# A change to a kernel

A Trainium2 kernel in Tile for eight cores. Each change is traced through the code before it is run; then its result is given, and at the end why.

## The inputs

From the reference program:

~~~python
kernel_name = 'mk_adj_resnorm_d1_adj_512_66fe6e'
~~~

The reference program's inputs, by name, type and shape, before any split over the cores:

~~~text
x: bfloat16 [128, 128, 512]
adj: bfloat16 [128, 128, 128]
L0_gnn_W1: bfloat16 [1024, 512]
L0_gnn_b1: bfloat16 [1024]
L0_gnn_gamma: bfloat16 [1024]
L0_gnn_beta: bfloat16 [1024]
L0_gnn_W2: bfloat16 [512, 1024]
L0_gnn_b2: bfloat16 [512]
~~~

## The kernel

This version passes the check below.

~~~python
import numpy as np
from concourse import bass, mybir
from concourse.libnrt import PhysicalAddress, get_dma_mask_from_physical, logical_to_physical_core_id
N_CORES = 8
G = 16
C = 128
D = 512
HID = 1024
HT = HID // 128
DK = D // 128
GROUPS = [2] * 7 + [1, 1]
SENDS = [(2 * k, 2, 0, 512) for k in range(5)] + [(g, 1, 0, 512) for g in range(10, 15)] + [
    (15, 1, 0, 256), (15, 1, 256, 256)]
N_DRAM = 4
EPS = 1e-5
FLT_MIN = 1.1754943508222875e-38
def input_shard_spec():
    m = ("core_a", "core_b", "hbm")
    return {
        "x": (m, None, None),
        "adj": (m, None, None),
        "L0_gnn_W2": (m, None),
    }
def kernel(tc, ins, outs):
    nc = tc.nc
    bf = mybir.dt.bfloat16
    f32 = mybir.dt.float32
    AF = mybir.ActivationFunctionType
    OP = mybir.AluOpType
    AX = mybir.AxisListType
    ET = mybir.EngineType
    x, adj = ins["x"], ins["adj"]
    w1, w2 = ins["L0_gnn_W1"], ins["L0_gnn_W2"]
    b1, b2 = ins["L0_gnn_b1"], ins["L0_gnn_b2"]
    gamma, beta = ins["L0_gnn_gamma"], ins["L0_gnn_beta"]
    out = outs[0]
    recv_dram = [nc.dram_tensor(f"recv_d{k}", (7, SENDS[k][1], C, D), bf) for k in range(N_DRAM)]
    from contextlib import ExitStack
    with ExitStack() as es:
        P = lambda name, bufs=1: es.enter_context(tc.sbuf_pool(name=name, bufs=bufs))
        const = P("const")
        recvp = P("recvp")
        ap_ = P("ap", 2)
        axp = P("axp", 2)
        rtp = P("rtp", 2)
        r2p = P("r2p", 2)
        xpp = P("xpp", 2)
        tp = P("tp", 3)
        zp = P("zp", 3)
        resp = P("resp", 3)
        smp = P("smp", 3)
        PS = lambda name, bufs: es.enter_context(tc.psum_pool(name=name, bufs=bufs))
        ps_u = PS("ps_u", 2)
        ps_z = PS("ps_z", 2)
        ps_y = PS("ps_y", 1)
        ps_p = PS("ps_p", 2)
        ps_s = PS("ps_s", 1)
        recv = [None] * N_DRAM + [
            recvp.tile([128, 7, SENDS[k][1], SENDS[k][3]], bf, name=f"recv{k}") for k in range(N_DRAM, len(SENDS))
        ]
        xt = const.tile([128, G, D], bf, name="xt")
        adjt = const.tile([128, 4, 512], bf, name="adjt")
        wb = const.tile([128, 4, 128], bf, name="wb")
        w1n = const.tile([128, 8, 512], bf, name="w1n")
        w1T = const.tile([128, 8, 4, 128], bf, name="w1T")
        w2n = const.tile([64, HID], bf, name="w2n")
        vecs = const.tile([24, 128], bf, name="vecs")
        vcol = const.tile([128, 24], f32, name="vcol")
        vcolb = const.tile([128, 24], bf, name="vcolb")
        b2n = const.tile([128, D], bf, name="b2n")
        b2h = const.tile([128, D], bf, name="b2h")
        gall = const.tile([128, 8, 576], bf, name="gall")
        ident = const.tile([128, 128], bf, name="ident")
        ident2 = const.tile([128, 128], bf, name="ident2")
        ones = const.tile([128, 128], bf, name="ones")
        ind = const.tile([128, 4], bf, name="ind")
        epst = const.tile([128, 1], f32, name="epst")
        AT = const.tile([128, G, 128], bf, name="AT")
        def load_adj(q):
            nc.sync.dma_start(out=adjt[:, q, :], in_=adj[4 * q:4 * q + 4].rearrange("g (p i) e -> (g p) (i e)", i=4))
        def load_wb(q0, q1):
            src = adj[:, 0, :].rearrange("(q g) e -> g q e", g=4)[:, q0:q1, :].unsqueeze(1).to_broadcast(
                [4, 32, q1 - q0, 128])
            nc.sync.dma_start(out=wb[:, q0:q1, :], in_=src)
        def load_w1(c):
            nc.sync.dma_start(out=w1n[:, 2 * c:2 * c + 2, :],
                              in_=w1[256 * c:256 * c + 256, :].rearrange("(t p) d -> p t d", p=128))
        def load_x(eng, g0, n):
            eng.dma_start(out=xt[:, g0:g0 + n, :], in_=x[g0:g0 + n].rearrange("g c d -> c g d"))
        es2 = ExitStack()
        es2.enter_context(tc.manual_schedule())
        load_adj(0)
        load_wb(0, 1)
        load_w1(0)
        load_x(nc.sync, 0, 2)
        load_w1(1)
        nc.sync.dma_start(out=w2n[:], in_=w2[:, :])
        load_w1(2)
        load_w1(3)
        load_x(nc.sync, 2, 2)
        load_adj(1)
        load_wb(1, 2)
        nc.sync.dma_start(out=b2n[:], in_=b2[:].unsqueeze(0).to_broadcast([128, D]))
        for q in (2, 3):
            load_adj(q)
            load_wb(q, q + 1)
        nc.vector.memset(ones[:], 1.0)
        nc.gpsimd.affine_select(
            out=ident[:], in_=ones[:], compare_op=OP.is_equal, fill=0.0, base=0,
            pattern=[[-1, 128]], channel_multiplier=1)
        nc.vector.memset(epst[:], EPS)
        for i, v in enumerate((b1, gamma, beta)):
            nc.gpsimd.dma_start(out=vecs[8 * i:8 * i + 8, :], in_=v[:].rearrange("(t p) -> t p", p=128))
        nc.gpsimd.affine_select(
            out=ident2[:], in_=ones[:], compare_op=OP.is_equal, fill=0.0, base=0,
            pattern=[[-1, 128]], channel_multiplier=1)
        nc.gpsimd.tensor_scalar(out=ident2[:], in0=ident2[:], scalar1=2.0, scalar2=None, op0=OP.mult)
        nc.vector.memset(ind[:], 0.0)
        for g in range(4):
            nc.vector.memset(ind[32 * g:32 * g + 32, g:g + 1], 1.0)
        warm = smp.tile([128, 1], f32, name="warm")
        nc.scalar.activation(warm[:], epst[:], AF.Sqrt)
        groups = [list(range(8))]
        shared = [gall[:]] + [r[:] for r in recv if r is not None] + [r[:] for r in recv_dram]
        n_steps = len(GROUPS)
        starts = [sum(GROUPS[:k]) for k in range(n_steps)]
        with tc.collective(replica_groups=groups, shared_outs=shared, sems=1 + len(SENDS)) as cc:
            def a_pre(q):
                H = ap_.tile([128, 4, 128], bf, name="H")
                a = adjt[:, q, :].rearrange("k (i e) -> k i e", i=4)
                nc.vector.tensor_scalar(out=H[:], in0=a, scalar1=0.0, scalar2=None, op0=OP.not_equal)
                prod = ap_.tile([128, 4, 128], bf, name="prod")
                dsum = smp.tile([128, 4], f32, name="dsum")
                for i in range(4):
                    nc.vector.scalar_tensor_tensor(out=prod[:, i, :], in0=a[:, i, :], scalar=0.0, in1=wb[:, q, :],
                                                   op0=OP.not_equal, op1=OP.mult, accum_out=dsum[:, i:i + 1])
                dn = smp.tile([128, 4], f32, name="dn")
                nc.vector.tensor_scalar(out=dn[:], in0=dsum[:], scalar1=FLT_MIN, scalar2=None, op0=OP.max)
                nc.vector.reciprocal(dn[:], dn[:])
                nc.vector.scalar_tensor_tensor(out=dn[:], in0=dsum[:], scalar=0.0, in1=dn[:],
                                               op0=OP.is_gt, op1=OP.mult)
                Hd = ap_.tile([128, 4, 128], bf, name="Hd")
                for i in range(4):
                    nc.vector.tensor_scalar(out=Hd[:, i, :], in0=H[:, i, :], scalar1=dn[:, i:i + 1], scalar2=None,
                                            op0=OP.mult)
                return H, Hd
            def a_t1(H):
                pdeg = ps_s.tile([128, 4], f32, name="sp")
                for i in range(4):
                    nc.tensor.matmul(pdeg[:], lhsT=H[:, i, :], rhs=ind[:], start=(i == 0), stop=(i == 3))
                bi = smp.tile([128, 4], f32, name="bi")
                nc.vector.tensor_scalar(out=bi[:], in0=pdeg[:], scalar1=1.0, scalar2=None, op0=OP.max)
                nc.vector.reciprocal(bi[:], bi[:])
                pT = ps_p.tile([128, 2, 4, 128], bf, name="pp")
                for i in range(4):
                    nc.tensor.transpose(pT[:, 0, i, :], H[:, i, :], ident[:])
                htb = ap_.tile([128, 512], bf, name="htb")
                nc.scalar.copy(htb[:].rearrange("e (k i) -> e i k", i=4), pT[:, 0])
                return pT, htb, bi
            def a_t2(Hd, pT, bi, halves=1):
                for i in range(4):
                    nc.tensor.transpose(pT[:, 1, i, :], Hd[:, i, :], ident[:])
                hts = ap_.tile([128, 512], bf, name="hts")
                w = 4 // halves
                for h in range(halves):
                    gsl = slice(h * w, h * w + w)
                    nc.vector.tensor_tensor(
                        out=hts[:].rearrange("e (g p i) -> e i g p", g=4, i=4)[:, :, gsl],
                        in0=pT[:, 1].rearrange("e i (g p) -> e i g p", g=4)[:, :, gsl],
                        in1=bi[:, gsl].unsqueeze(1).unsqueeze(3).to_broadcast([128, 4, w, 32]), op=OP.mult)
                return hts
            def a_s(q, htb, hts, g0=0, g1=4):
                pS = ps_p.tile([128, g1 - g0, 128], f32, name="pp")
                for g in range(g0, g1):
                    cs = slice(128 * g, 128 * g + 128)
                    nc.tensor.matmul(pS[:, g - g0, :], lhsT=htb[:, cs], rhs=hts[:, cs], start=True, stop=True)
                nc.scalar.copy(AT[:, 4 * q + g0:4 * q + g1, :], pS[:])
            def w1_chunk(c, pool, name, engs):
                pw = pool.tile([128, 2, 4, 128], bf, name=name)
                for t in range(2):
                    for dk in range(DK):
                        nc.tensor.transpose(pw[:, t, dk, :], w1n[:, 2 * c + t, dk * 128:(dk + 1) * 128], ident[:])
                if engs == "a":
                    nc.scalar.copy(w1T[:, 2 * c:2 * c + 2], pw[:])
                else:
                    nc.vector.tensor_copy(w1T[:, 2 * c:2 * c + 2], pw[:])
            def build_ax(g0, n, engs):
                ax = axp.tile([128, DK, n, 128], bf, name="ax")
                for j in range(n):
                    px = ps_p.tile([128, DK, 128], f32, name="pp")
                    for dk in range(DK):
                        nc.tensor.matmul(px[:, dk, :], lhsT=xt[:, g0 + j, dk * 128:(dk + 1) * 128],
                                         rhs=AT[:, g0 + j, :], start=True, stop=True)
                    if engs[j] == "a":
                        nc.scalar.copy(ax[:, :, j, :], px[:])
                    else:
                        nc.vector.tensor_copy(ax[:, :, j, :], px[:])
                return ax
            H, Hd = a_pre(0)
            pT, htb, bi = a_t1(H)
            w1_chunk(0, ps_u, "pu", "a")
            hts = a_t2(Hd, pT, bi, 2)
            pv = ps_s.tile([128, 24], f32, name="sp")
            nc.tensor.matmul(pv[:], lhsT=vecs[:], rhs=ident[:24, :24], start=True, stop=True)
            nc.vector.tensor_copy(vcol[:], pv[:])
            nc.vector.tensor_copy(vcolb[:], pv[:])
            pg = ps_y.tile([128, 8, 64], bf, name="py")
            for t in range(HT):
                nc.tensor.transpose(pg[:, t, :], w2n[:, t * 128:(t + 1) * 128], ident[:64, :64])
            w2T = const.tile([128, 8, 64], bf, name="w2T")
            nc.vector.tensor_copy(w2T[:], pg[:])
            a_s(0, htb, hts, 0, 2)
            wg = const.tile([128, 8, 64], f32, name="wg")
            nc.gpsimd.tensor_tensor(out=wg[:], in0=w2T[:],
                                    in1=vcol[:, 8:16].unsqueeze(2).to_broadcast([128, 8, 64]), op=OP.mult)
            ax = build_ax(0, GROUPS[0], "va")
            w1_chunk(1, ps_u, "pu", "v")
            def w2_mid():
                pb = ps_s.tile([128, 2, 64], f32, name="sp")
                for m in range(2):
                    for t in range(HT):
                        nc.tensor.matmul(pb[:, m, :],
                                         lhsT=vcolb[:, 8 * (m + 1) + t:8 * (m + 1) + t + 1].to_broadcast([128, 128]),
                                         rhs=w2T[:, t, :], start=(t == 0), stop=(t == HT - 1))
                gs = const.tile([128, 576], bf, name="gs")
                mean = const.tile([128, 64], f32, name="mean")
                nc.vector.tensor_scalar(out=mean[:], in0=pb[:, 0, :], scalar1=1.0 / HID, scalar2=None, op0=OP.mult)
                nc.vector.tensor_tensor(out=gs[:, 0:512].rearrange("p (t o) -> p t o", t=8), in0=wg[:],
                                        in1=mean[:].unsqueeze(1).to_broadcast([128, 8, 64]), op=OP.subtract)
                nc.vector.tensor_copy(gs[:, 512:576], pb[:, 1, :])
                inc = cc.remote_dma_broadcast_einops(
                    gall[:], gs[:], remote_sem=cc.sems[0], repeat="R p f -> S p R f")
                for g in range(4, G, 4):
                    load_x(nc.gpsimd, g, 4)
                nc.gpsimd.tensor_scalar(out=b2h[:], in0=b2n[:], scalar1=0.5, scalar2=None, op0=OP.mult)
                return inc
            def layer1(k, n, ax, hooks, rT, r2):
                for t in range(HT):
                    pu = ps_u.tile([128, n * 128], f32, name="pu")
                    for dk in range(DK):
                        nc.tensor.matmul(pu[:], lhsT=w1T[:, t, dk, :],
                                         rhs=ax[:, dk].rearrange("p a b -> p (a b)"),
                                         start=(dk == 0), stop=(dk == DK - 1))
                    nc.scalar.activation(rT[:, t, :], pu[:], AF.Relu, bias=vcol[:, t:t + 1], scale=1.0)
                    if t in hooks:
                        hooks[t]()
                return rT, r2
            def trees_pool(n, rT):
                sl = r2p.tile([128, 2, 2, n * 128], bf, name="sl")
                if n > 1:
                    s1 = r2p.tile([128, 4, n * 128], bf, name="s1")
                    nc.gpsimd.tensor_tensor(out=s1[:], in0=rT[:, 0:4, :], in1=rT[:, 4:8, :], op=OP.add)
                    nc.gpsimd.tensor_tensor(out=sl[:, 0], in0=s1[:, 0:2, :], in1=s1[:, 2:4, :], op=OP.add)
                return sl
            def squares(rT, r2, hs=(0, 1)):
                for h in hs:
                    nc.scalar.activation(r2[:, 4 * h:4 * h + 4, :], rT[:, 4 * h:4 * h + 4, :], AF.Square)
            def trees(n, r2, sl):
                l1 = r2p.tile([128, 4, n * 128], bf, name="l1")
                nc.vector.tensor_tensor(out=l1[:], in0=r2[:, 0:4, :], in1=r2[:, 4:8, :], op=OP.add)
                nc.vector.tensor_tensor(out=sl[:, 1], in0=l1[:, 0:2, :], in1=l1[:, 2:4, :], op=OP.add)
            class Stats:
                def __init__(self, k, rT, sl, r2=None):
                    n = GROUPS[k]
                    st = ps_s.tile([128, 2, n], f32, name="sp")
                    for j in range(n):
                        cs = slice(j * 128, (j + 1) * 128)
                        for m, (full, part) in enumerate(((rT if n == 1 else None, 0), (r2, 1))):
                            src, cnt = (full, HT) if full is not None else (sl[:, part], 2)
                            for t in range(cnt):
                                nc.tensor.matmul(st[:, m, j:j + 1], lhsT=src[:, t, cs], rhs=ones[:, 0:1],
                                                 start=(t == 0), stop=(t == cnt - 1))
                    ss = smp.tile([128, 2, n], f32, name="ss")
                    nc.vector.tensor_scalar(out=ss[:], in0=st[:], scalar1=1.0 / HID, scalar2=None, op0=OP.mult)
                    self.var = var = smp.tile([128, n], f32, name="var")
                    nc.vector.tensor_tensor(out=var[:], in0=ss[:, 0, :], in1=ss[:, 0, :], op=OP.mult)
                    nc.vector.tensor_tensor(out=var[:], in0=ss[:, 1, :], in1=var[:], op=OP.subtract)
                    nc.vector.tensor_scalar(out=var[:], in0=var[:], scalar1=0.0, scalar2=EPS, op0=OP.max, op1=OP.add)
                    self.rstd = smp.tile([128, n], f32, name="rstd")
                def root(self):
                    nc.scalar.activation(self.var[:], self.var[:], AF.Sqrt)
                def recip(self):
                    nc.vector.reciprocal(self.rstd[:], self.var[:])
            def stats(k, rT, sl):
                st = Stats(k, rT, sl)
                st.root()
                st.recip()
                return st.rstd
            def z_mm(pz, rT, j, hooks):
                cs = slice(j * 128, (j + 1) * 128)
                for t in range(HT):
                    nc.tensor.matmul(pz[:], lhsT=rT[:, t, cs], rhs=gall[:, :, t * 64:(t + 1) * 64],
                                     start=(t == 0), stop=(t == HT - 1))
                    if (j, t) in hooks:
                        hooks[(j, t)]()
            def z_out(p, pz, rstd, j):
                zs = zp.tile([128, 8, 64], bf, name="zs")
                nc.vector.scalar_tensor_tensor(
                    out=zs[:], in0=pz[:].rearrange("p (a b) -> p a b", b=64), scalar=rstd[:, j:j + 1],
                    in1=gall[:, :, 512:576], op0=OP.mult, op1=OP.add)
                p.zss.append(zs)
            def layer2a(k, rT, rstd, p, hooks):
                for j in range(GROUPS[k]):
                    pz = ps_z.tile([128, D], f32, name="pz")
                    z_mm(pz, rT, j, hooks)
                    z_out(p, pz, rstd, j)
            class LastGraph:
                h = 256
                def __init__(self, k):
                    g, h = starts[k], self.h
                    self.g = g
                    self.pys = [ps_y.tile([128, h], f32, name="py"), ps_s.tile([128, h], f32, name="sp")]
                    for i in range(2):
                        cs = slice(i * h, i * h + h)
                        nc.tensor.matmul(self.pys[i][:], lhsT=AT[:, g, :], rhs=gall[:, 4 * i:4 * i + 4, 512:576],
                                         start=True, stop=False)
                        nc.tensor.matmul(self.pys[i][:], lhsT=ident2[:], rhs=xt[:, g, cs], start=False, stop=False)
                        nc.tensor.matmul(self.pys[i][:], lhsT=ones[0:1, :], rhs=b2n[0:1, cs], start=False, stop=False)
                def out(self, pz, rstd):
                    h, pys = self.h, self.pys
                    zs = zp.tile([128, D], bf, name="zs")
                    nc.vector.tensor_scalar(out=zs[:, 0:h], in0=pz[:, 0:h], scalar1=rstd[:], scalar2=None, op0=OP.mult)
                    nc.scalar.activation(zs[:, h:D], pz[:, h:D], AF.Copy, scale=rstd[:])
                    bs = smp.tile([128, 2, 6], f32, name="bs2")
                    for i in range(2):
                        nc.tensor.matmul(pys[i][:], lhsT=AT[:, self.g, :], rhs=zs[:, i * h:i * h + h],
                                         start=False, stop=True)
                        nc.vector.bn_stats(out=bs[:, i, :], in_=pys[i][:])
                    mv = smp.tile([128, 2], f32, name="mvl")
                    nc.vector.bn_aggr(out=mv[:], in_=bs[:])
                    sd = smp.tile([128, 1], f32, name="sd")
                    nc.scalar.activation(sd[:], mv[:, 1:2], AF.Sqrt, bias=epst[:])
                    nc.vector.reciprocal(sd[:], sd[:])
                    nm = smp.tile([128, 1], f32, name="nm")
                    nc.vector.scalar_tensor_tensor(out=nm[:], in0=mv[:, 0:1], scalar=-1.0, in1=sd[:],
                                                   op0=OP.mult, op1=OP.mult)
                    res = [resp.tile([128, 1, h], bf, name=f"resh{i}", bufs=1) for i in range(2)]
                    nc.vector.tensor_scalar(out=res[0][:, 0, :], in0=pys[0][:], scalar1=sd[:], scalar2=nm[:],
                                            op0=OP.mult, op1=OP.add)
                    nc.scalar.activation(res[1][:, 0, :], pys[1][:], AF.Identity, bias=nm[:], scale=sd[:])
                    send(len(SENDS) - 2, res[0][:])
                    send(len(SENDS) - 1, res[1][:])
            class L2b:
                def __init__(self, k):
                    self.k, self.g0, self.n = k, starts[k], GROUPS[k]
                    self.single = (self.g0 >= 10)
                    self.zss, self.xps, self.ts = [], [], []
                    self.mv = smp.tile([128, self.n, 2], f32, name="mv")
                def y(self, j):
                    py = ps_y.tile([128, D], f32, name="py")
                    nc.tensor.matmul(py[:], lhsT=AT[:, self.g0 + j, :], rhs=self.zss[j][:].rearrange("p a b -> p (a b)"),
                                     start=True, stop=True)
                    tt = tp.tile([128, D], f32, name="tt")
                    nc.vector.scalar_tensor_tensor(out=tt[:], in0=self.xps[j][:], scalar=2.0, in1=py[:],
                                                   op0=OP.mult, op1=OP.add)
                    bs = smp.tile([128, 6], f32, name="bs")
                    nc.vector.bn_stats(out=bs[:], in_=tt[:])
                    nc.vector.bn_aggr(out=self.mv[:, j, :], in_=bs[:])
                    self.ts.append(tt)
                def xp(self):
                    for j in range(self.n):
                        xp = xpp.tile([128, D], f32, name=f"xp{j}")
                        nc.gpsimd.tensor_tensor(out=xp[:], in0=xt[:, self.g0 + j, :], in1=b2h[:], op=OP.add)
                        self.xps.append(xp)
                def root(self, j):
                    self.sd = smp.tile([128, 1], f32, name="sd")
                    nc.scalar.activation(self.sd[:], self.mv[:, j, 1:2], AF.Sqrt, bias=epst[:])
                def res(self, j):
                    nc.vector.reciprocal(self.sd[:], self.sd[:])
                    res = resp.tile([128, 1, D], bf, name="res1", bufs=2)
                    nc.vector.tensor_scalar(out=res[:, 0, :], in0=self.ts[j][:], scalar1=self.mv[:, j, 0:1],
                                            scalar2=self.sd[:], op0=OP.subtract, op1=OP.mult)
                    send(self.g0 + j - 5, res[:])
                def fin(self, j=None):
                    j0, n, idx = (j, 1, self.g0 + j - 5) if self.single else (0, self.n, self.k)
                    sd = smp.tile([128, n], f32, name="sd")
                    nc.scalar.activation(sd[:], self.mv[:, j0:j0 + n, 1], AF.Sqrt, bias=epst[:])
                    nc.vector.reciprocal(sd[:], sd[:])
                    nm = smp.tile([128, n], f32, name="nm")
                    nc.vector.scalar_tensor_tensor(out=nm[:], in0=self.mv[:, j0:j0 + n, 0], scalar=-1.0, in1=sd[:],
                                                   op0=OP.mult, op1=OP.mult)
                    res = resp.tile([128, n, D], bf, name="res")
                    for j in range(n):
                        nc.scalar.activation(res[:, j, :], self.ts[j0 + j][:], AF.Identity, bias=nm[:, j:j + 1],
                                             scale=sd[:, j:j + 1])
                    send(idx, res[:])
            def send(k, res):
                g0, n, c0, w = SENDS[k]
                sem = cc.sems[1 + k]
                by_rank = out[:, :, c0:c0 + w].rearrange("(r g) c d -> r g c d", g=G)[:, g0:g0 + n]
                for arm in tc.SwitchCoreId([ET.Pool, ET.SP], n=512):
                    rank = arm.logical % 8
                    base = arm.logical - rank
                    node = arm.node_id_4
                    p0 = logical_to_physical_core_id(base, node)
                    if rank != 0:
                        tgt = PhysicalAddress.from_phys(p0, node_id=node)
                        dst = recv[k][:, rank - 1] if recv[k] is not None else \
                            recv_dram[k][rank - 1].rearrange("n c d -> c n d")
                        cc.remote_dma(dst, res, remote_sem=sem, pid=tgt.pnc, routing_id=tgt.rid,
                                      dma_engine_mask=get_dma_mask_from_physical(arm.pa.phys, p0))
                    else:
                        total = sum(
                            bin(get_dma_mask_from_physical(logical_to_physical_core_id(base + r, node), p0)).count("1")
                            for r in range(1, 8))
                        nc.sync.dma_start(out=by_rank[0].rearrange("n c d -> c n d"), in_=res)
                        src = recv[k][:] if recv[k] is not None else recv_dram[k][:]
                        cc.wait_inc(sem, total, acquire=[src])
                        if recv[k] is not None and n == 1:
                            nc.sync.dma_start(out=by_rank[1:8, 0].rearrange("r c d -> c r d"), in_=recv[k][:, :, 0, :])
                        else:
                            for r in range(1, 8):
                                if recv[k] is not None:
                                    nc.sync.dma_start(out=by_rank[r].rearrange("n c d -> c n d"), in_=recv[k][:, r - 1])
                                else:
                                    nc.sync.dma_start(out=by_rank[r], in_=recv_dram[k][r - 1])
            state = {}
            inc = w2_mid()
            es2.close()
            tc.no_sync_barrier()
            prev, pend = None, None
            last = n_steps - 1
            def add(hk, key, fn):
                old = hk.get(key)
                hk[key] = (lambda: (old(), fn())) if old else fn
            def pre(q):
                state["H"] = a_pre(q)
            def tr(q):
                H, Hd = state["H"]
                pT, htb, bi = a_t1(H)
                state["hh"] = (htb, a_t2(Hd, pT, bi))
            for k in range(7):
                n = GROUPS[k]
                hk = {}
                nxt = L2b(k - 1) if k > 0 else None
                if k == 0:
                    add(hk, 0, lambda: w1_chunk(2, ps_z, "pz", "a"))
                    add(hk, 2, lambda: w1_chunk(3, ps_z, "pz", "v"))
                    add(hk, 4, lambda: a_s(0, htb, hts, 2, 4))
                else:
                    add(hk, 1, nxt.xp)
                if pend is not None:
                    add(hk, 0, lambda p=pend: p.y(0))
                    add(hk, 2, lambda p=pend: p.y(1))
                    add(hk, 7, lambda p=pend: p.fin())
                if k in (0, 2, 4):
                    add(hk, 5, lambda q=k // 2 + 1: pre(q))
                if k == 1:
                    add(hk, 1, lambda: tr(1))
                    add(hk, 6, lambda: a_s(1, *state["hh"]))
                if k in (3, 5):
                    add(hk, 3, lambda q=(k + 1) // 2: a_s(q, *state["hh"]))
                rT = rtp.tile([128, HT, n * 128], bf, name="rT")
                r2 = r2p.tile([128, HT, n * 128], bf, name="r2")
                layer1(k, n, ax, hk, rT, r2)
                if k == 0:
                    cc.wait_inc(cc.sems[0], inc, acquire=[gall[:]])
                if prev is not None:
                    rstd = stats(k - 1, *prev)
                ax = build_ax(starts[k + 1], GROUPS[k + 1], "vv")
                squares(rT, r2)
                sl = trees_pool(n, rT)
                hz = {}
                if k in (2, 4):
                    add(hz, (0, 3), lambda q=k // 2 + 1: tr(q))
                if prev is None:
                    trees(n, r2, sl)
                else:
                    add(hz, (1, 2), lambda: trees(n, r2, sl))
                    layer2a(k - 1, prev[0], rstd, nxt, hz)
                    pend = nxt
                prev = (rT, sl)
            tc.no_sync_barrier()
            with tc.manual_schedule():
                p5, p6, p7 = pend, L2b(6), L2b(7)
                p6.xp()
                p7.xp()
                rT6, sl6 = prev
                rT7 = rtp.tile([128, HT, 128], bf, name="rT")
                r27 = r2p.tile([128, HT, 128], bf, name="r2")
                hk = {}
                add(hk, 0, lambda: p5.y(0))
                add(hk, 3, lambda: p5.y(1))
                add(hk, 6, lambda: p5.root(0))
                layer1(7, 1, ax, hk, rT7, r27)
                p5.res(0)
                p5.root(1)
                st6 = Stats(6, rT6, sl6)
                st6.root()
                ax8 = build_ax(15, 1, "v")
                p5.res(1)
                st6.recip()
                squares(rT7, r27)
                pz = ps_z.tile([128, D], f32, name="pz")
                z_mm(pz, rT6, 0, {})
                z_out(p6, pz, st6.rstd, 0)
                sl7 = trees_pool(1, rT7)
                trees(1, r27, sl7)
                pz = ps_z.tile([128, D], f32, name="pz")
                hz = {}
                add(hz, (1, 3), lambda: (p6.y(0), p6.root(0)))
                add(hz, (1, 5), lambda: state.update(st7=Stats(7, rT7, sl7)))
                z_mm(pz, rT6, 1, hz)
                st7 = state["st7"]
                st7.root()
                z_out(p6, pz, st6.rstd, 1)
                p6.res(0)
                st7.recip()
                pz = ps_z.tile([128, D], f32, name="pz")
                z_mm(pz, rT7, 0, {(0, 3): lambda: (p6.y(1), p6.root(1))})
                p6.res(1)
                z_out(p7, pz, st7.rstd, 0)
                rT8 = rtp.tile([128, HT, 128], bf, name="rT")
                r28 = r2p.tile([128, HT, 128], bf, name="r2")
                hk = {}
                add(hk, 4, lambda: p7.y(0))
                add(hk, 5, lambda: squares(rT8, r28, (0,)))
                layer1(8, 1, ax8, hk, rT8, r28)
                squares(rT8, r28, (1,))
                p7.root(0)
                p7.res(0)
                pz = ps_z.tile([128, D], f32, name="pz")
                hz = {}
                def mid():
                    st8 = Stats(8, rT8, None, r28)
                    st8.root()
                    st8.recip()
                    state["st8"] = st8
                    state["lg"] = LastGraph(8)
                add(hz, (0, 5), mid)
                z_mm(pz, rT8, 0, hz)
                state["lg"].out(pz, state["st8"].rstd)
~~~

## The check

Each version is built for the chip and then run in the instruction-level simulator with its race detector on. The run must end, and the outputs must be finite and agree with the reference within bounds. A version can fail by a data race, a semaphore race, a deadlock, NaN or inf, wrong values, a read of memory that it has not written, or a refusal by the build. The simulator fills memory that was never written with NaN and refuses most reads of bytes that still belong to an earlier tile. Tile gives a tile its slot at its first write; tiles of one tag take their slots in the order in which the code first writes them, while other ready work may be reordered; a deadlock over slots is found when the kernel is built.

## Change 1, to the kernel above

~~~diff
--- before.py
+++ after.py
@@ -306,21 +306,30 @@
                     z_out(p, pz, rstd, j)
             class LastGraph:
                 h = 256
-                def __init__(self, k):
-                    g, h = starts[k], self.h
-                    self.g = g
-                    self.pys = [ps_y.tile([128, h], f32, name="py"), ps_s.tile([128, h], f32, name="sp")]
+                def __init__(self, k, rT):
+                    self.g, self.rT = starts[k], rT
+                    self.pzs = [ps_z.tile([128, self.h], f32, name="pz") for _ in range(2)]
+                def z(self, i, hooks):
+                    for t in range(HT):
+                        nc.tensor.matmul(self.pzs[i][:], lhsT=self.rT[:, t, :],
+                                         rhs=gall[:, 4 * i:4 * i + 4, t * 64:(t + 1) * 64],
+                                         start=(t == 0), stop=(t == HT - 1))
+                        if t in hooks:
+                            hooks[t]()
+                def pre(self):
+                    g, h = self.g, self.h
+                    self.pys = [ps_y.tile([128, h], f32, name="py"), ps_p.tile([128, h], f32, name="pp")]
                     for i in range(2):
                         cs = slice(i * h, i * h + h)
                         nc.tensor.matmul(self.pys[i][:], lhsT=AT[:, g, :], rhs=gall[:, 4 * i:4 * i + 4, 512:576],
                                          start=True, stop=False)
                         nc.tensor.matmul(self.pys[i][:], lhsT=ident2[:], rhs=xt[:, g, cs], start=False, stop=False)
                         nc.tensor.matmul(self.pys[i][:], lhsT=ones[0:1, :], rhs=b2n[0:1, cs], start=False, stop=False)
-                def out(self, pz, rstd):
-                    h, pys = self.h, self.pys
+                def out(self, rstd):
+                    h, pys, pzs = self.h, self.pys, self.pzs
                     zs = zp.tile([128, D], bf, name="zs")
-                    nc.vector.tensor_scalar(out=zs[:, 0:h], in0=pz[:, 0:h], scalar1=rstd[:], scalar2=None, op0=OP.mult)
-                    nc.scalar.activation(zs[:, h:D], pz[:, h:D], AF.Copy, scale=rstd[:])
+                    nc.vector.tensor_scalar(out=zs[:, 0:h], in0=pzs[0][:], scalar1=rstd[:], scalar2=None, op0=OP.mult)
+                    nc.scalar.activation(zs[:, h:D], pzs[1][:], AF.Copy, scale=rstd[:])
                     bs = smp.tile([128, 2, 6], f32, name="bs2")
                     for i in range(2):
                         nc.tensor.matmul(pys[i][:], lhsT=AT[:, self.g, :], rhs=zs[:, i * h:i * h + h],
@@ -335,9 +344,9 @@
                     nc.vector.scalar_tensor_tensor(out=nm[:], in0=mv[:, 0:1], scalar=-1.0, in1=sd[:],
                                                    op0=OP.mult, op1=OP.mult)
                     res = [resp.tile([128, 1, h], bf, name=f"resh{i}", bufs=1) for i in range(2)]
-                    nc.vector.tensor_scalar(out=res[0][:, 0, :], in0=pys[0][:], scalar1=sd[:], scalar2=nm[:],
-                                            op0=OP.mult, op1=OP.add)
                     nc.scalar.activation(res[1][:, 0, :], pys[1][:], AF.Identity, bias=nm[:], scale=sd[:])
+                    nc.vector.tensor_scalar(out=res[0][:, 0, :], in0=pys[0][:], scalar1=mv[:, 0:1], scalar2=sd[:],
+                                            op0=OP.subtract, op1=OP.mult)
                     send(len(SENDS) - 2, res[0][:])
                     send(len(SENDS) - 1, res[1][:])
             class L2b:
@@ -362,14 +371,36 @@
                         xp = xpp.tile([128, D], f32, name=f"xp{j}")
                         nc.gpsimd.tensor_tensor(out=xp[:], in0=xt[:, self.g0 + j, :], in1=b2h[:], op=OP.add)
                         self.xps.append(xp)
+                def xpa(self, j):
+                    g = self.g0 + j
+                    pa = ps_s.tile([128, 1], f32, name="sp")
+                    nc.tensor.matmul(pa[:], lhsT=AT[:, g, :], rhs=ones[:, 0:1], start=True, stop=True)
+                    ah = smp.tile([128, 1], f32, name="ah")
+                    nc.vector.tensor_scalar(out=ah[:], in0=pa[:], scalar1=0.5, scalar2=None, op0=OP.mult)
+                    ab = xpp.tile([128, 8, 64], f32, name="ab", bufs=1)
+                    nc.gpsimd.tensor_scalar(out=ab[:], in0=gall[:, :, 512:576], scalar1=ah[:], scalar2=None, op0=OP.mult)
+                    xp = xpp.tile([128, D], f32, name=f"xpa{g}", bufs=1)
+                    nc.gpsimd.tensor_tensor(out=xp[:], in0=xt[:, g, :], in1=b2h[:], op=OP.add)
+                    nc.gpsimd.tensor_tensor(out=xp[:], in0=xp[:], in1=ab[:].rearrange("p a b -> p (a b)"), op=OP.add)
+                    self.xps.append(xp)
+                def z_act(self, pz, rstd, j):
+                    zs = zp.tile([128, 8, 64], bf, name="zs")
+                    nc.scalar.activation(zs[:].rearrange("p a b -> p (a b)"), pz[:], AF.Copy, scale=rstd[:, j:j + 1])
+                    self.zss.append(zs)
                 def root(self, j):
                     self.sd = smp.tile([128, 1], f32, name="sd")
                     nc.scalar.activation(self.sd[:], self.mv[:, j, 1:2], AF.Sqrt, bias=epst[:])
-                def res(self, j):
+                def res(self, j, eng):
                     nc.vector.reciprocal(self.sd[:], self.sd[:])
                     res = resp.tile([128, 1, D], bf, name="res1", bufs=2)
-                    nc.vector.tensor_scalar(out=res[:, 0, :], in0=self.ts[j][:], scalar1=self.mv[:, j, 0:1],
-                                            scalar2=self.sd[:], op0=OP.subtract, op1=OP.mult)
+                    if eng == "v":
+                        nc.vector.tensor_scalar(out=res[:, 0, :], in0=self.ts[j][:], scalar1=self.mv[:, j, 0:1],
+                                                scalar2=self.sd[:], op0=OP.subtract, op1=OP.mult)
+                    else:
+                        nm = smp.tile([128, 1], f32, name="nm")
+                        nc.vector.scalar_tensor_tensor(out=nm[:], in0=self.mv[:, j, 0:1], scalar=-1.0, in1=self.sd[:],
+                                                       op0=OP.mult, op1=OP.mult)
+                        nc.scalar.activation(res[:, 0, :], self.ts[j][:], AF.Identity, bias=nm[:], scale=self.sd[:])
                     send(self.g0 + j - 5, res[:])
                 def fin(self, j=None):
                     j0, n, idx = (j, 1, self.g0 + j - 5) if self.single else (0, self.n, self.k)
@@ -461,6 +492,12 @@
                 squares(rT, r2)
                 sl = trees_pool(n, rT)
                 hz = {}
+                if k == 5:
+                    p6, p7 = L2b(6), L2b(7)
+                    p6.xpa(0)
+                if k == 6:
+                    p6.xpa(1)
+                    p7.xpa(0)
                 if k in (2, 4):
                     add(hz, (0, 3), lambda q=k // 2 + 1: tr(q))
                 if prev is None:
@@ -472,9 +509,7 @@
                 prev = (rT, sl)
             tc.no_sync_barrier()
             with tc.manual_schedule():
-                p5, p6, p7 = pend, L2b(6), L2b(7)
-                p6.xp()
-                p7.xp()
+                p5 = pend
                 rT6, sl6 = prev
                 rT7 = rtp.tile([128, HT, 128], bf, name="rT")
                 r27 = r2p.tile([128, HT, 128], bf, name="r2")
@@ -483,50 +518,49 @@
                 add(hk, 3, lambda: p5.y(1))
                 add(hk, 6, lambda: p5.root(0))
                 layer1(7, 1, ax, hk, rT7, r27)
-                p5.res(0)
+                p5.res(0, "a")
                 p5.root(1)
                 st6 = Stats(6, rT6, sl6)
                 st6.root()
+                p5.res(1, "a")
                 ax8 = build_ax(15, 1, "v")
-                p5.res(1)
                 st6.recip()
+                pz = ps_z.tile([128, D], f32, name="pz")
+                z_mm(pz, rT6, 0, {})
+                p6.z_act(pz, st6.rstd, 0)
                 squares(rT7, r27)
                 pz = ps_z.tile([128, D], f32, name="pz")
-                z_mm(pz, rT6, 0, {})
-                z_out(p6, pz, st6.rstd, 0)
+                z_mm(pz, rT6, 1, {(1, 4): lambda: p6.y(0)})
                 sl7 = trees_pool(1, rT7)
                 trees(1, r27, sl7)
+                p6.z_act(pz, st6.rstd, 1)
+                p6.root(0)
+                p6.res(0, "a")
                 pz = ps_z.tile([128, D], f32, name="pz")
                 hz = {}
-                add(hz, (1, 3), lambda: (p6.y(0), p6.root(0)))
-                add(hz, (1, 5), lambda: state.update(st7=Stats(7, rT7, sl7)))
-                z_mm(pz, rT6, 1, hz)
+                add(hz, (0, 1), lambda: state.update(st7=Stats(7, rT7, sl7)))
+                add(hz, (0, 4), lambda: p6.y(1))
+                z_mm(pz, rT7, 0, hz)
                 st7 = state["st7"]
                 st7.root()
-                z_out(p6, pz, st6.rstd, 1)
-                p6.res(0)
                 st7.recip()
-                pz = ps_z.tile([128, D], f32, name="pz")
-                z_mm(pz, rT7, 0, {(0, 3): lambda: (p6.y(1), p6.root(1))})
-                p6.res(1)
-                z_out(p7, pz, st7.rstd, 0)
+                p7.z_act(pz, st7.rstd, 0)
                 rT8 = rtp.tile([128, HT, 128], bf, name="rT")
                 r28 = r2p.tile([128, HT, 128], bf, name="r2")
                 hk = {}
+                add(hk, 2, lambda: (p6.root(1), p6.res(1, "v")))
                 add(hk, 4, lambda: p7.y(0))
-                add(hk, 5, lambda: squares(rT8, r28, (0,)))
                 layer1(8, 1, ax8, hk, rT8, r28)
-                squares(rT8, r28, (1,))
+                squares(rT8, r28, (0,))
+                nc.vector.tensor_tensor(out=r28[:, 4:8, :], in0=rT8[:, 4:8, :], in1=rT8[:, 4:8, :], op=OP.mult)
                 p7.root(0)
-                p7.res(0)
-                pz = ps_z.tile([128, D], f32, name="pz")
-                hz = {}
+                p7.res(0, "a")
+                lg = LastGraph(8, rT8)
                 def mid():
-                    st8 = Stats(8, rT8, None, r28)
-                    st8.root()
-                    st8.recip()
-                    state["st8"] = st8
-                    state["lg"] = LastGraph(8)
-                add(hz, (0, 5), mid)
-                z_mm(pz, rT8, 0, hz)
-                state["lg"].out(pz, state["st8"].rstd)
+                    state["st8"] = Stats(8, rT8, None, r28)
+                    state["st8"].root()
+                    state["st8"].recip()
+                lg.z(0, {5: mid})
+                lg.z(1, {})
+                lg.pre()
+                lg.out(state["st8"].rstd)
~~~

### Trace

1. The diff, hunk by hunk.
- `LastGraph`: takes `rT8`. It has two `pz` tiles [128,256] in `ps_z`, with `z(i)` filling one half each. `pre` takes its second bank from `ps_p`/`pp` instead of `ps_s`/`sp`. `out` reads `pzs`, and `res[0]` is now subtract/mult.
- `L2b`: gains `xpa` (tags `sp`, `ah`, `ab`, `xpa12..14`) and `z_act` (tag `zs`). `res` gains an engine argument and an `nm` tile on the ACT path.
- Loop: `p6` and `p7` are built at k=5, and `xpa` is called at k=5 and k=6.
- Tail: `xp()` of p6/p7 is removed, z and res work moves to ACT, root/res/squares/stats are reordered, and half of the last square goes to VectorE.

2. Space. PSUM pools are unchanged: 2+2+1+2+1 = 8 banks. `pa` is one fp32 column in `sp`, and each [128,256] fp32 half is 1 KiB, inside one bank.
SBUF grows by `ab` 2048 + 3×2048 = 8192 bytes, plus `ah`. Approximate totals: const 61 K, recv 57344, ap 10240, axp 4096, rtp 8192, r2p 20480, xpp 8192, tp 6144, zp 3072, resp 9216, smp about 2 K, near 190 K. With the growth this is near 199 K, against about 208 KiB. It fits by more than 5 KiB.

3. Is the algebra of `z_act` right? It writes `pz*rstd` and drops the `gall[:, :, 512:576]` term c that `z_out` adds. The product A(z + 1c) equals Az + (A1)c.
`pa` = `lhsT=AT[:, g, :]` with `rhs=ones[:, 0:1]`, so row c of `pa` is sum over p of AT[p,g,c], which is A1. `ah` is half of it, `ab` = c·ah, and `xp` = x + b2/2 + (A1)c/2. In `y`, `scalar=2.0` gives 2x + b2 + (A1)c + py, the same value as before. p5 still uses `z_out` with `xp`, so c enters once in each graph.

4. Does `xpa` read written data? p6 has g0 = 12 and p7 has g0 = 14. AT 12..15 is written by `a_s(3)`, the hook at t=3 of k=5, with q=(5+1)//2=3. `p6.xpa(0)` is traced after `layer1(5)`, so the write precedes it; g=13 and 14 follow at k=6. `b2h` comes from `w2_mid`, and `xt` 12..15 is loaded there too. `gall` is acquired at k=0 by `cc.wait_inc(cc.sems[0], inc, acquire=[gall[:]])`, long before.

5. Is `xpa` legal on GpSimd? It reads `gall`, `ah`, `xt`, `b2h` and `ab`, all SBUF; `pa` in PSUM is read by VectorE only. The Trainium skill forbids GpSimd any PSUM access, and none occurs. Each Pool add keeps its own partitions, so no core reads another core's share, and Tile orders the in-place `xp` add. `ah` is an fp32 [128,1] scalar.

6. Slots of `xpa` in the automatic part. First writes of `sp`: k=5 stats(4), xpa(12); k=6 stats(5), xpa(13), xpa(14); then the tail. Each is freed by a VectorE read traced immediately after. `ab` has one slot, and its only reader is the following Pool add. Each `xpa{g}` tag has one tile, so nothing reuses it.
Are the `mv` tiles of p6/p7 troublesome, being made before p5's? A slot comes at first write: p4.y, p5.y, p6.y, p7.y. With 3 slots p7 reuses p4's, read by `fin` at k=6. Closed.

7. In the manual tail, program order holds per engine, so a deadlock needs a slot whose old reader is traced after the new first write.
- `pz`: rT6/0, then rT6/1, then rT7, then the two halves. rT7 reuses rT6/0, whose `z_act` is earlier. The halves reuse rT6/1 and rT7, both read by `z_act` before `lg.z(0)`.
- `zs`, 3 slots, sequence p4z1, p5z0, p5z1, p6z0, p6z1, p7z, lg. p6z0 waits for p4.y(1) (k=6), p6z1 for p5.y(0), p7z for p5.y(1), lg for p6.y(0). All are earlier.
- `tt`, 3 slots: p6t0 reuses p4t1 (`fin`), p6t1 reuses p5t0 (`p5.res(0)`), p7t0 reuses p5t1 (`p5.res(1)`). All are earlier.

8. Remaining slots. `py`: p5y0, p5y1, p6y0, p6y1, p7y0, lg; each earlier `tt` read is traced before the next. `pp`: the last user is `ax8`, copied out by VectorE well before `lg.pre`. `sp`: st6, st7, st8, each read by `ss` at once.
`rT8` reuses rT6, whose last reader is `z_mm(pz, rT6, 1, ...)`, traced before layer1(8). `r27` reuses k=5's r2 and `r28` k=6's, both consumed by `trees` there. `sl7` reuses sl5, read by stats(5) at k=6.

9. The sends. Indices are g−5: p5 5, 6; p6 7, 8; p7 9; then 10, 11. The call order is res(p5,0), res(p5,1), res(p6,0), res(p6,1) in hook 2 of layer1(8), res(p7,0), last two. That order is the same on each core, so rank 0's successive waits match.
`res1` has 2 slots: p6.res(0) waits for the DMA reading p5.res(0), which is issued before rank 0's `wait_inc` for that send. Later local copies sit behind earlier waits, but peers need nothing from rank 0 after the broadcast. No cycle.

10. Root and stats order. `self.sd` is a single name: p5 root0, res0, root1, res1; p6 root0, res0, then in hook 2 root1, res1. No overwrite intervenes. p6.y(1) is hook (0,4) of `z_mm(rT7)`, before root(1). p6.y(0) is hook (1,4) with j=1, so the key fires; `(0,1)` and `(0,4)` fire with j=0.
`Stats(7)` reads `sl7[:,1]` from `trees(1, r27, sl7)`, itself after `squares(rT7, r27)`. `sl7[:,0]` is never written, but with n == 1 the mean reads `rT` instead. Closed by `rT if n == 1 else None`.

11. Last graph. `z(i)` uses `gall[:, 4*i:4*i+4, t*64:...]`, 4×64 = 256 columns, matching columns i·256. `mid` at t=5 of z(0) runs statistics in another bank in the middle of an accumulation; the skill's PSUM page says `first_mm` clears only its own bank's bits, so the open sum survives. Both r28 halves are written: 0:4 by `squares(..., (0,))`, 4:8 by VectorE.
In `pre` and `out` each bank gets start, two middles and a stop, with no other writer. In `out` ACT and VectorE read separate banks for `pzs`, and for `pys` in the two `res` writes; `bn_stats` on `pys[1]` comes before ACT's read, which needs the `sd` and `nm` made from it. `res[0]` = (y−mean)·sd equals the old form, and `nm` still serves `res[1]`.

12. Operand checks. `AF.Copy` with a per-partition `scale` is the form `out` already used, from PSUM to bf16 SBUF. `Identity` takes fp32 `nm` and `sd`. The paired scalars `mv[:, 0:1]` and `sd` share fp32, as the skill requires. The VectorE square has two SBUF inputs starting in the same quadrant.

13. No fault stands. The riskiest access is the new Pool read of `gall` and `ah` in `xpa`; it is closed by the k=0 acquire and by `ah` being written just before. Residual doubt lies with builder rules for the GpSimd pointer-scalar form and with the long-lived tiles crossing into the manual block. The forecast is a pass.

Verdict before the run: it passes the check (chance of passing: 86 in 100).

### Result

The version passed the check.

## Why change 1 passed

A near version read memory that it had not written, or went out of bounds:

~~~text
concourse.bass_interp.WorkerFailure: Worker process crashed during simulation: 1 (exit code 1), 2 (exit code 1), 3 (exit code 1), 4 (exit code 1), 5 (exit code 1), 6 (exit code 1), 7 (exit code 1), 8 (exit code 1)
Worker 1 raised RuntimeError: Attempt to read data for sbuf tensor AT_167 (id: 31) accessed memory that's uninitialized
(The other workers' errors are in this exception's `raised`, and on stderr.)
~~~

From that version to this one:

~~~diff
--- before.py
+++ after.py
@@ -493,8 +493,8 @@
                 sl = trees_pool(n, rT)
                 hz = {}
-                if k == 4:
+                if k == 5:
                     p6, p7 = L2b(6), L2b(7)
                     p6.xpa(0)
-                if k == 5:
+                if k == 6:
                     p6.xpa(1)
                     p7.xpa(0)
~~~

The change could most easily have broken in the timing of `xpa`, which reads a slice of `AT` that is filled late. `p6` is `L2b(6)`, so `starts[6]` is 12, and `p6.xpa(0)` multiplies with `lhsT=AT[:, g, :]` at g = 12.

Slices 12 to 15 have one writer, `nc.scalar.copy(AT[:, 4 * q + g0:4 * q + g1, :], pS[:])` with q = 3. That is the hook `a_s(q, *state["hh"])` at t = 3 of `layer1` for k = 5, since (5+1)//2 = 3.

The near version called `p6.xpa(0)` under `if k == 4:`. By then only `a_s(0)`, `a_s(1)` and `a_s(2)` had been traced, filling slices 0 to 11. No earlier writer existed to depend on, and the simulator stopped on uninitialized `AT`. The message names the tensor, not the slice; slice 12 follows from the code.

In this version `if k == 5:` stands after `layer1(k, n, ax, hk, rT, r2)`, so the copy is traced first and Tile orders the matmul after it. `xpa` reads slices 13 and 14 at k = 6. The rule, no read before the first write, comes from the check and the message; the order comes from the code.

The dropped bias term is kept exactly in algebra: `ah` times `gall[:, :, 512:576]` goes into `xp` at half size, and `scalar=2.0` doubles it.

The trace in hindsight. The forecast was right. Step 4 decided it: it traced `AT` 12..15 to `a_s(3)` at k=5 and placed `p6.xpa(0)` after `layer1(5)`. That is the very order the near version lacked. Step 3 closed the value risk. The slot chains in steps 6 to 8 (3 for `zs` and `tt`, 2 for `pz`, `rT` and `r2`) recount correctly, and so does the 8192-byte growth in step 2. No step's conclusion is false, but step 9 words `cc.wait_inc` as a wait: by default it executes nothing and only declares the count, and it is rank 0's later reads of the buffers in `acquire=` that wait for it. The result settles step 13's two doubts for the build and simulator: the Pool pointer-scalar form was accepted, and tiles made in the loop could be used in the manual block. Neither is shown on a chip (not run).

To carry over. When work moves from a late block into an unrolled loop, find for each slice it reads the iteration and hook that first write that slice, and check that the new call is traced after it.
